# A change to a kernel

A Trainium2 kernel in raw Bass. Each change is traced through the code before it is run; then its result is given, and at the end why.

## The inputs

From the reference program:

~~~python
kernel_name = 'mk_decoder_postln_d4_seqx_r8_b44de6'
~~~

The reference program's inputs, by name, type and shape:

~~~text
x: float32 [4, 512, 128]
ctx_1024: float32 [4, 77, 128]
mask_1x1xSxS2_ik0: int32 [1, 1, 512, 77]
L0_attn_Wq: float32 [128, 128]
L0_attn_bq: float32 [128]
L0_attn_Wk: float32 [128, 128]
L0_attn_bk: float32 [128]
L0_attn_Wv: float32 [128, 128]
L0_attn_bv: float32 [128]
L0_attn_Wo: float32 [128, 128]
L0_attn_bo: float32 [128]
L0_xattn_Wk1: float32 [16, 128, 8]
L0_xattn_Wv1: float32 [16, 128, 8]
L0_xattn_Wq1: float32 [16, 128, 8]
L0_xattn_Wo1: float32 [128, 128]
L0_xattn_bo1: float32 [128]
L0_xattn_Wk2: float32 [16, 128, 8]
L0_xattn_Wv2: float32 [16, 128, 8]
L0_xattn_Wq2: float32 [16, 128, 8]
L0_xattn_Wo2: float32 [128, 128]
L0_xattn_bo2: float32 [128]
L0_xattn_Wf: float32 [128, 128]
L0_xattn_bf: float32 [128]
L0_xattn_g1: float32 [128]
L0_xattn_b1: float32 [128]
L0_xattn_g2: float32 [128]
L0_xattn_b2: float32 [128]
L0_xattn_g3: float32 [128]
L0_xattn_b3: float32 [128]
L0_ffn_w_int8: int32 [128, 128]
L0_ffn_weight_scale: float32 []
L0_ffn_bias: float32 [128]
L1_attn_Wq: float32 [128, 128]
L1_attn_bq: float32 [128]
L1_attn_Wk: float32 [128, 128]
L1_attn_bk: float32 [128]
L1_attn_Wv: float32 [128, 128]
L1_attn_bv: float32 [128]
L1_attn_Wo: float32 [128, 128]
L1_attn_bo: float32 [128]
L1_xattn_Wq: float32 [128, 128]
L1_xattn_bq: float32 [128]
L1_xattn_Wk: float32 [128, 128]
L1_xattn_bk: float32 [128]
L1_xattn_Wv: float32 [128, 128]
L1_xattn_bv: float32 [128]
L1_xattn_Wo: float32 [128, 128]
L1_xattn_bo: float32 [128]
L1_ffn_Wr: float32 [128, 8]
L1_ffn_br: float32 [8]
L1_ffn_W1: float32 [8, 128, 512]
L1_ffn_b1: float32 [8, 512]
L1_ffn_W2: float32 [8, 512, 128]
L1_ffn_b2: float32 [8, 128]
L2_attn_encoder_hidden_states: float32 [1, 256, 128]
L2_attn_scorer_logits: float32 [1, 256]
L2_attn_ln1_g: float32 [128]
L2_attn_ln1_b: float32 [128]
L2_attn_c_attn_w: float32 [128, 384]
L2_attn_c_attn_b: float32 [384]
L2_attn_attn_proj_w: float32 [128, 128]
L2_attn_attn_proj_b: float32 [128]
L2_attn_lnx_g: float32 [128]
L2_attn_lnx_b: float32 [128]
L2_attn_q_attn_w: float32 [128, 128]
L2_attn_q_attn_b: float32 [128]
L2_attn_x_kv_w: float32 [128, 256]
L2_attn_x_kv_b: float32 [256]
L2_attn_x_proj_w: float32 [128, 128]
L2_attn_x_proj_b: float32 [128]
L2_attn_ln2_g: float32 [128]
L2_attn_ln2_b: float32 [128]
L2_attn_fc_w: float32 [128, 512]
L2_attn_fc_b: float32 [512]
L2_attn_mlp_proj_w: float32 [512, 128]
L2_attn_mlp_proj_b: float32 [128]
L2_xattn_Wq: float32 [128, 128]
L2_xattn_bq: float32 [128]
L2_xattn_Wk: float32 [128, 128]
L2_xattn_bk: float32 [128]
L2_xattn_Wv: float32 [128, 128]
L2_xattn_bv: float32 [128]
L2_xattn_Wo: float32 [128, 128]
L2_xattn_bo: float32 [128]
L2_ffn_Wr: float32 [128, 16]
L2_ffn_br: float32 [16]
L2_ffn_W1: float32 [16, 128, 512]
L2_ffn_b1: float32 [16, 512]
L2_ffn_W2: float32 [16, 512, 128]
L2_ffn_b2: float32 [16, 128]
L3_attn_in_proj_weight: float32 [3072, 128]
L3_attn_in_proj_bias: float32 [3072]
L3_attn_out_proj_weight: float32 [128, 1024]
L3_attn_out_proj_bias: float32 [128]
L3_xattn_Wq: float32 [128, 128]
L3_xattn_bq: float32 [128]
L3_xattn_Wk: float32 [128, 128]
L3_xattn_bk: float32 [128]
L3_xattn_Wv: float32 [128, 128]
L3_xattn_bv: float32 [128]
L3_xattn_Wo: float32 [128, 128]
L3_xattn_bo: float32 [128]
L3_ffn_ws1: float32 [128, 128]
L3_ffn_bs1: float32 [128]
L3_ffn_ws2: float32 [128, 128]
L3_ffn_bs2: float32 [128]
L3_ffn_We1: float32 [31, 128, 128]
L3_ffn_Be1: float32 [31, 128]
L3_ffn_We2: float32 [31, 128, 128]
L3_ffn_Be2: float32 [31, 128]
L3_ffn_Wr: float32 [128, 31]
L3_ffn_br: float32 [31]
~~~

## The kernel

This version passes the check below. Parts that the changes do not touch are left out, as marked.

~~~python
from contextlib import ExitStack
import numpy as np
import concourse.bass as bass
from concourse import mybir
F32 = mybir.dt.float32
BF16 = mybir.dt.bfloat16
I32 = mybir.dt.int32
ALU = mybir.AluOpType
ACT = mybir.ActivationFunctionType
AX_X = mybir.AxisListType.X
P = 128
B, S, D = 4, 512, 128
QT = S // P
# ... lines 14 to 21 left out
HG = 4
# ... lines 23 to 50 left out
    at, out = 0, {}
# ... lines 52 to 63 left out
class Own:
    def __init__(self, eng, sem):
        self.eng, self.sem, self.n = eng, sem, 0
    def mark(self, ins):
        ins.then_inc(self.sem, 1)
        self.n += 1
    def wait(self):
        since(self.eng, self.sem, self.n)
# ... lines 72 to 115 left out
OPENS = ("q", "k", "v", "rq", "rk", "rows", "gather", "turn", "out", "back", "hidden", "logits", "ranks")
# ... lines 117 to 131 left out
class Plan:
    def __init__(self, chains, turns, routing):
        self.at = []
# ... lines 135 to 160 left out
    def light(self, job):
# ... lines 162 to 164 left out
        if job.kind in ("load", "unload"):
            self.put(t + 2.0 * u, "back", job)
# ... lines 167 to 214 left out
    def finish(self, job, t):
# ... lines 216 to 225 left out
        self.put(t + 1.0, "back", job)
# ... lines 227 to 316 left out
    def needs(self, item):
        task, x = item[0:2]
        job = x
        before = self.before.get(job)
# ... lines 321 to 423 left out
        if task == "back":
            return [] if job.kind in ("load", "unload") else [("post_c" if job.post == "tail" else "post_b", x)]
        if task == "back_evac":
            return [("back", x)]
# ... lines 428 to 536 left out
    def passes(self, item):
# ... lines 538 to 540 left out
        if task == "max":
            c, banks = x.job.att, x.job.att.max_steps[item[2]]
            bank, t = banks[item[3]], banks[0][0][0]
            if c.wide:
                half = (HG * x.g + bank[0][1]) // 8
                mask = P if c.masks == "causal" else max(2 - t, 0) * P if c.masks == "tril2" else 0
                return [(half, columns(c.keys_of[t]))] * len(bank) + [(half, columns(len(bank) * mask))] * (2 if mask else 0)
# ... lines 548 to 550 left out
        if task == "exp":
# ... lines 552 to 554 left out
            score = [(half, columns(S - c.first_q[k])) for half in halves]
# ... lines 556 to 563 left out
        return [("all", {"q": 0.9, "rq": 0.9, "rk": 0.9, "k": 0.05 + 0.85 * wide, "v": 0.1 + wide, "rows": 0.3, "gather": 0.6,
                         "turn": 0.6, "back": 0.6, "local": 2.3, "hidden": 0.9,
                         "logits": 0.8 * self.routing.span, "ranks": 0.3 * self.routing.span,
                         "out": 3.9 if task == "out" and x.kind == "mlp" else 1.2}[task])]
    def count(self):
        self.atts = [j for j in self.jobs if j.kind == "att"]
        self.before, last = {}, {}
# ... lines 571 to 576 left out
        after = self.after(items)
# ... lines 578 to 582 left out
        self.use, self.roots, rooted = {}, {}, 0
# ... lines 584 to 590 left out
        def ready(engine, item):
# ... lines 592 to 596 left out
            if item[0] == "root" and self.roots.get((item[1], item[2])) != rooted:
# ... lines 598 to 614 left out
        while any(waiting.values()):
# ... lines 616 to 646 left out
            if engine == "PE":
# ... lines 648 to 656 left out
                for where, length in self.passes(item):
                    length /= clock
                    new = "halves" if where in (0, 1) else where
                    before = max(half_free)
                    begin = max(issue, half_free[where] if new == "halves" else before)
                    if new != kind:
                        begin = max(begin, before + 0.1 / clock)
                    kind, issue, end = new, begin + 0.02, max(end, begin + length)
                    for half in (where,) if new == "halves" else (0, 1):
                        half_free[half] = begin + length
                    active += max(0.0, begin + length - max(before, begin))
                if end > at:
                    free[engine] = max(issue, max(half_free) - 0.25, (min(half_free) if kind == "halves" else end) - 0.05)
            elif engine == "SP" or task == "k_move":
                free[engine] = at + (1.3 if task == "rows_evac" and not x.job.att.wide else 0.65)
                ended["ISSUED", item] = free[engine]
                end = free[engine] + 1.8
            elif engine == "NONE":
                end = at
            else:
                end = at + self.length(engine, item)
                free[engine] = end
            ended[engine, item] = end
            closed = self.closes(item)
            if closed in bank_of and engine != "SP":
                bank_free[bank_of.pop(closed)] = (at + 0.75 if task == "post_a" else end) + 0.1
            if task in ("post_a", "quant_a"):
                self.roots[x, 1 if (x.kind == "quantized" and task == "post_a") else 0] = len(self.roots)
            if task == "post_b" and x.post == "tail":
                self.roots[x, 1] = len(self.roots)
            rooted += task == "root"
def build(nc, io):
    ctx = ExitStack()
    with ctx:
        def sb(name, shape, dt=F32):
            return ctx.enter_context(nc.sbuf_tensor(name, shape, dt))
        def ps(name, shape):
            return ctx.enter_context(nc.psum_tensor(name, shape, F32))
        pack = sb("pack", [P, PACK_W])
        rows = sb("rows", [3, ROW_W], BF16)
        def col(name, a=0, b=None):
            at, width = PACK_AT[name]
            return pack[:, at + a:at + (width if b is None else b)]
        def row(name):
            at, width = ROW_AT[name]
            return rows[:, at:at + width]
        ident = col("ident")
        ones = sb("ones", [3, P], BF16)
        ident_bf = sb("ident_bf", [P, 2, P], BF16)
        masks_bf = sb("masks_bf", [P, 2, 6 * P], BF16)
        ctx_mask_q = sb("ctx_mask_q", [P, QT * SC], BF16)
        ctx_mask_k = sb("ctx_mask_k", [P, S], BF16)
        zeros_bf = sb("zeros_bf", [3, S], BF16)
        w_q8 = sb("w_q8", [P, D])
        earlier_bf = sb("earlier_bf", [P, 2, P], BF16)
# ... lines 712 to 718 stand in the diff
        hres = sb("hres", [P, B, QT, D])
        ctxT = sb("ctxT", [P, B, SC])
        xT_flat = xT[:].rearrange("p u n -> p (u n)")
        xT_tiles = xT_flat.rearrange("p (c u n) -> p c u n", c=QT, u=B)
        xT_groups = xT_flat.rearrange("p (r u m) -> p r u m", u=B, m=32)
        q_stack = sb("q_stack", [P, Q_SLOTS, H // 2, S], BF16)
        k_stack = sb("k_stack", [P, K_SLOTS, H // 2, S], BF16)
        kc_stack = sb("kc_stack", [P, C_SLOTS, H // 2, SC], BF16)
        work = sb("work", [P, 4, S])
        q_full, k_full, q_tmp, k_tmp = (work[:, n, :] for n in range(4))
        q_parts = sb("q_parts", [P, 3, S], BF16)
        k_parts = sb("k_parts", [P, 3, S], BF16)
        values = sb("values", [P, K_SLOTS, QT, H, 32])
        c_values = sb("c_values", [P, C_SLOTS, 1, H, 32])
        o_raw = sb("o_raw", [P, S])
        probs = sb("probs", [P, 2, HG, S])
        maxima = sb("maxima", [P, 2, QT, H])
        max_parts = sb("max_parts", [P, 2, QT, 2 * H], BF16)
        max_rows = sb("max_rows", [2 * H, 2, S], BF16)
        recip = sb("recip", [P, QT * HG])
        ot = sb("ot", [P, QT, D])
        oT = sb("oT", [P, S])
        stats = sb("stats", [P, QT, 6])
        mean_var = sb("mean_var", [P, B, QT, 2])
        roots = sb("roots", [P, B, QT])
        half = sb("half", [P, QT])
        pool_t = sb("pool_t", [P, 2, QT])
        peak = sb("peak", [P, B, 2, QT])
        rstd = sb("rstd", [P, QT])
        var_eps = sb("var_eps", [P, QT])
        newton = sb("newton", [P, QT])
        logits = sb("logits", [P, QT, 32])
        rprobs = sb("rprobs", [P, QT, 32])
        picks_f = sb("picks_f", [P, K2, QT, E2])
        gates = sb("gates", [P, B, QT, 32])
        e_b2 = sb("e_b2", [32, 3, D])
        staged = sb("staged", [P, 2 * QT * RW])
        routing = sb("routing", [P, 320])
        ring = values[:].rearrange("p k t h e -> p (k t h e)")
        spare = k_stack[:].rearrange("p s h n -> p (s h n)").bitcast(F32)
        in_w = spare[:, 0:3 * LP]
        out_w = spare[:, 3 * LP:4 * LP].rearrange("p (j d) -> p j d", d=D)
        sum_heads = q_parts[:].rearrange("p a n -> p (a n)").bitcast(F32)[:, 0:8 * 32]
        outT3 = q_parts[:].rearrange("p a n -> p (a n)").bitcast(F32)[:, 8 * 32:8 * 32 + S]
        same_token = k_parts[:].rearrange("p a n -> p (a n)").bitcast(F32)[:, 0:32]
        hid = sb("hid", [P, FT1, S])
        psM = ps("psM", [P, 4, 512])
        psE = ps("psE", [P, 2, 512])
        psA = ps("psA", [P, 512])
        psB = ps("psB", [P, 512])
        loads = ctx.enter_context(nc.semaphore("loads"))
        pack_loaded = ctx.enter_context(nc.semaphore("pack_loaded"))
# ... lines 771 to 787 left out
        with Stage(nc, "cast", "zeroed", "halves_cast", "rolled", "row_parts", "own") as (
                block, cast, zeroed, halves_cast, rolled, row_parts, own):
            mask_q_i = work[:, 0, 0:QT * SC].bitcast(I32)
            mask_k_i = work[0:SC, 1, :].bitcast(I32)
            w_q8_i = work[:, 2, 0:D].bitcast(I32)
            mask_f = hres[:].rearrange("p u t d -> p (u t d)")[:, 0:6 * P]
            per = ROW_W // P
            row_f = work[:, 3, 0:per]
            row_high, row_mid, row_low = (work[:, 3, a:a + per // 2].bitcast(BF16) for a in (64, 128, 192))
            @block.sync
            def _(sp):
# ... lines 799 to 806 left out
                for b in range(B):
                    sp.dma_start(xt[:, b], io["x"].rearrange("b (t p) d -> p b t d", p=P)[:, b]).then_inc(loads, 16)
# ... lines 809 to 819 left out
            def _(pool):
# ... lines 821 to 830 left out
                nc.gpsimd.memset(half[:], -0.5)
# ... lines 832 to 844 left out
            def _(dve):
                me = Own(dve, own)
# ... lines 847 to 860 left out
                me.mark(nc.vector.tensor_tensor(row_f, row_f, row_high, ALU.subtract))
# ... lines 862 to 864 left out
                me.mark(nc.vector.tensor_tensor(row_low, row_f, row_mid, ALU.subtract))
                me.wait()
                dve.sem_inc(row_parts, 1)
        def inverse_root(me, y, v, t=None):
            n = v.shape[1]
            me.mark(nc.vector.tensor_scalar(y.bitcast(I32), v.bitcast(I32), -0.5, 1597463007.0, ALU.mult, ALU.add))
            me.wait()
            for _ in range(4):
                t = newton[:, 0:n] if t is None else t
                me.mark(nc.vector.scalar_tensor_tensor(out=t, in0=y, scalar=-0.5, in1=y, op0=ALU.mult, op1=ALU.mult))
                me.wait()
                me.mark(nc.vector.tensor_tensor(t, t, v, ALU.mult))
                me.wait()
                me.mark(nc.vector.scalar_tensor_tensor(out=y, in0=t, scalar=1.5, in1=y, op0=ALU.add, op1=ALU.mult))
                me.wait()
        def layer_norm(me, out, src, eps):
# ... lines 881 to 885 left out
            for t in range(n):
                me.mark(nc.vector.bn_aggr(mean_var[:, 0, t, :], stats[:, t, :]))
            me.wait()
            me.mark(nc.vector.tensor_scalar(var_eps[:, 0:n], mean_var[:, 0, 0:n, 1], eps, None, ALU.add))
            me.wait()
            inverse_root(me, rstd[:, 0:n], var_eps[:, 0:n])
            for t in range(n):
                me.mark(nc.vector.tensor_scalar(out[:, t, :], src[:, t, :], mean_var[:, 0, t, 0:1], rstd[:, t:t + 1],
                                                ALU.subtract, ALU.mult))
# ... lines 895 to 925 left out
        def parts(me, engine, src, tmp, out, n):
            me.mark(engine.tensor_copy(out[:, 0, 0:n], src[:, 0:n]))
            me.wait()
            me.mark(engine.tensor_tensor(tmp[:, 0:n], src[:, 0:n], out[:, 0, 0:n], ALU.subtract))
# ... lines 930 to 932 left out
            return engine.tensor_tensor(out[:, 2, 0:n], tmp[:, 0:n], out[:, 1, 0:n], ALU.subtract)
        class Routing:
            def __init__(self, li, n_exp, top, span, late):
# ... lines 936 to 962 left out
                if late:
                    hres_f = hres[:].rearrange("p u t d -> p (u t d)")
# ... lines 965 to 986 left out
            def stage_rows(self, me, k, u, j):
# ... lines 988 to 990 left out
                me.mark(nc.gpsimd.tensor_copy(to[:, :, 0:D], xt[:, u]))
# ... lines 992 to 1060 left out
            def place(self, me, k0, src, free):
# ... lines 1062 to 1069 left out
                me.mark(nc.vector.tensor_tensor(self.short, self.short, self.before, ALU.subtract))
                me.mark(nc.vector.tensor_tensor(self.before, self.before, counted, ALU.add))
                me.wait()
                me.mark(nc.vector.tensor_tensor(rank, src[:, 0:self.G * n].rearrange("p (t e) -> p t e", e=n),
                                                self.every(self.short), ALU.subtract))
                me.mark(nc.vector.tensor_scalar(self.gap, self.before, P / 2 - 0.5, 1.0 / P, ALU.add, ALU.mult))
                me.wait()
                me.eng.sem_inc(free, 1)
# ... lines 1078 to 1081 left out
                me.mark(nc.vector.tensor_tensor(self.new, self.gap, self.tiles, ALU.subtract))
                me.mark(nc.vector.tensor_tensor(inside(a), self.gap, self.tiles, ALU.subtract))
# ... lines 1084 to 1095 left out
                me.mark(nc.vector.tensor_tensor(self.begin, self.end, self.new, ALU.subtract))
# ... lines 1097 to 1100 left out
                if k0:
                    me.mark(nc.vector.tensor_tensor(self.gap, self.open_row, self.begin, ALU.subtract))
# ... lines 1103 to 1120 left out
            def list_pages(self, me, last):
# ... lines 1122 to 1134 left out
                else:
                    me.mark(nc.vector.scalar_tensor_tensor(out=self.gap, in0=self.end, scalar=float(P), in1=self.open_row,
                                                           op0=ALU.mult, op1=ALU.subtract))
# ... lines 1138 to 1155 left out
        def segment(plan, weights, meanwhile=None, rest_needed=False):
# ... lines 1157 to 1209 left out
            with Stage(nc, "max_scored", "max_taken", "exp_scored", "exp_taken", "pv_done", "x_full0", "x_full1",
# ... lines 1211 to 1270 left out
                def _(pe):
# ... lines 1272 to 1303 left out
                    for item in plan.order["PE"]:
# ... lines 1305 to 1399 left out
                        elif task == "q":
                            if plan.before[job]:
                                wait_freed(pe, plan.before[job], "back")
# ... lines 1403 to 1405 left out
                        elif task == "k":
                            if job.att.own_keys:
                                wait_freed(pe, plan.before[job], "back")
# ... lines 1409 to 1411 left out
                        elif task == "v":
                            c = job.att
                            if c.own_keys:
                                wait_freed(pe, plan.before[job], "back")
# ... lines 1416 to 1469 left out
                        elif task == "hidden":
                            f = item[2]
                            wait_freed(pe, plan.before[job], "back")
                            out, full = bank_x(job, "hidden", f)
                            nc.tensor.matmul(out[:, :], col("fc", f * P, (f + 1) * P), xT[:, job.u, :], start=True,
# ... lines 1475 to 1486 left out
                        elif task == "out":
                            if job.kind == "linear":
                                wait_freed(pe, plan.before[job], "back")
# ... lines 1490 to 1494 left out
                            else:
                                w, bias = weights[job.kind]
                                tokens_out(pe, out, xT[:, job.u], w, bias).then_inc(full, 1)
                        elif task == "logits":
                            n, G = routing.n, routing.G
                            for j in job.part:
                                wait_freed(pe, plan.before[j], "back")
# ... lines 1502 to 1505 left out
                            for g in range(G):
                                u, t = job.part[g // QT].u, g % QT
                                tokens = xT_tiles[:, t, u] if routing.late else xT[:, u, t * P:(t + 1) * P]
# ... lines 1509 to 1515 left out
                        elif task == "back":
                            if job.kind not in ("load", "unload"):
                                pe.wait_ge(turn_ready, turned_no[job])
                            out, full = bank_x(job, "back")
                            src = xT[:, job.u].rearrange("p (t n) -> p t n", n=P) if job.kind == "unload" else job.dest
                            turn(pe, out, src).then_inc(full, 1)
                @block.scalar
                def _(act):
                    for item in plan.order["ACT"]:
# ... lines 1525 to 1577 left out
                        elif task == "turn_evac" and job.kind == "quantized":
                            src, free = wait_full(act, job, "turn")
                            nc.scalar.copy(xT[:, job.u, :], src[:, :]).then_inc(free, 1)
# ... lines 1581 to 1585 left out
                        elif task == "gelu":
# ... lines 1587 to 1594 left out
                            act.sem_inc(gelu_done, 1)
                        elif task == "back_evac":
                            src, free = wait_full(act, job, "back")
                            if job.kind == "unload":
                                nc.scalar.copy(flat(xt[:, job.u]), src[:, :]).then_inc(free, 1)
                            elif job.affine:
                                g, b = (col(v) for v in job.affine)
                                nc.scalar.activation(xT[:, job.u, :], src[:, :], ACT.Identity, bias=b, scale=g)\
                                    .then_inc(free, 1)
                            else:
                                x_to = job.att.q(job.u) if job.att and job.att.q is x_tile_unit else xT[:, job.u, :]
                                nc.scalar.copy(x_to, src[:, :]).then_inc(free, 1)
                @block.vector
                def _(dve):
                    me = Own(dve, own_dve)
                    def measure(job, part, src):
                        n = plan.roots[job, part]
# ... lines 1612 to 1615 left out
                        for t in range(QT):
                            last = nc.vector.bn_aggr(mean_var[:, job.u, t, :], stats[:, t, :])
                        last.then_inc(stats_done, 1)
                    def normalise(job, part, out, src):
                        u = job.u
                        dve.wait_ge(root_done, plan.roots[job, part] + 1)
                        for t in range(QT):
                            me.mark(nc.vector.tensor_scalar(out[:, t, :], src[:, t, :], mean_var[:, u, t, 0:1],
                                                            roots[:, u, t:t + 1], ALU.subtract, ALU.mult))
                        me.wait()
# ... lines 1626 to 1634 left out
                    for item in plan.order["DVE"]:
# ... lines 1636 to 1691 left out
                        elif task == "split":
# ... lines 1693 to 1703 left out
                            nc.vector.tensor_tensor(low, top, high, ALU.subtract).then_inc(max_split, 1)
# ... lines 1705 to 1729 left out
                        elif task == "quant_a":
                            u = job.u
                            n = plan.roots[job, 0]
                            me.mark(nc.vector.tensor_tensor(flat(hres[:, u]), flat(xt[:, u]), flat(xt[:, u]), ALU.mult))
                            me.wait()
                            me.mark(nc.vector.tensor_reduce(peak[:, u, 0, :], hres[:, u], AX_X, ALU.add))
                            me.wait()
                            since(dve, stats_done, n)
                            nc.vector.tensor_scalar(mean_var[:, u, :, 1], peak[:, u, 0, :], 1.0 / D, None, ALU.mult)\
                                .then_inc(stats_done, 1)
                        elif task == "quant_b":
                            u = job.u
                            dve.wait_ge(root_done, plan.roots[job, 0] + 1)
                            quant_scale(me, u)
                        elif task == "quant_c":
                            quant_round(me, job.u)
                            dve.sem_inc(quant_ready, 1)
                        elif task == "post_a" and job.post == "norm":
                            measure(job, 0, xt[:, job.u])
                        elif task == "post_a":
# ... lines 1750 to 1752 left out
                            to = hres if job.post in ("inner", "inner2", "mlp") else yt
                            if job.post in ("std", "inner"):
                                nc.vector.tensor_tensor(flat(to[:, u]), src[:, :], flat(xt[:, u]), ALU.add).then_inc(free, 1)
                            elif job.post == "relu":
                                nc.vector.scalar_tensor_tensor(out=flat(yt[:, u]), in0=src[:, :], scalar=0.0,
                                                               in1=flat(xt[:, u]), op0=ALU.max, op1=ALU.add).then_inc(free, 1)
# ... lines 1759 to 1764 left out
                            else:
                                nc.vector.tensor_tensor(flat(hres[:, u]), src[:, :], flat(hres[:, u]), ALU.add)\
                                    .then_inc(free, 1)
                            wait_freed(dve, job, "out")
                            if job.post == "mlp":
                                me.mark(nc.vector.tensor_tensor(flat(yt[:, u]), flat(hres[:, u]), flat(xt[:, u]), ALU.add))
# ... lines 1771 to 1773 left out
                        elif task == "post_b":
                            u = job.u
                            part = 1 if job.kind == "quantized" else 0
                            src = {"norm": xt, "inner": hres, "inner2": hres}.get(job.post, yt)
                            to = xt if job.post in ("std", "mlp") else yt
                            normalise(job, part, to[:, u], src[:, u])
                            if job.post == "twice":
                                gain_shift(yt[:, u], "g2", "b2")
                            if job.post == "tail":
                                gain_shift(yt[:, u], "g3", "b3")
                                me.mark(nc.vector.tensor_tensor(flat(yt[:, u]), flat(yt[:, u]), flat(xt[:, u]), ALU.add))
                                me.wait()
                                measure(job, 1, yt[:, u])
                            else:
                                dve.sem_inc(turn_ready, 1)
                        elif task == "pick_a":
# ... lines 1790 to 1796 left out
                            me.mark(nc.vector.tensor_tensor(routing.grid(routing.lg), src, routing.each(routing.peak),
                                                            ALU.subtract))
                            me.wait()
                            dve.sem_inc(free, 1)
                            dve.sem_inc(route_shifted, 1)
                        elif task == "pick_b":
# ... lines 1803 to 1805 left out
                            dve.sem_inc(route_picked, 1)
                        elif task == "slots":
                            src, free = wait_full(dve, job, "ranks")
                            routing.place(me, route_at[job.part[0]], src, free)
                            dve.sem_inc(route_placed, 1)
# ... lines 1811 to 1813 left out
                        elif task == "post_c":
                            normalise(job, 1, xt[:, job.u], yt[:, job.u])
                            dve.sem_inc(turn_ready, 1)
                @block.gpsimd
                def _(pool):
                    me = Own(pool, own_pool)
                    q_before = k_before = None
                    for item in plan.order["POOL"]:
# ... lines 1822 to 1852 left out
                        elif task == "label":
# ... lines 1854 to 1856 left out
                            pool.sem_inc(route_labelled, 1)
# ... lines 1858 to 1862 left out
                        elif task == "root":
                            part = item[2]
                            u, n = job.u, plan.roots[job, part]
                            eps = 1e-6 if job.post in ("relu", "twice", "tail") and part == 0 or (
                                job.kind == "quantized" and part == 0) else 1e-5
                            v, t, y = pool_t[:, 0, :], pool_t[:, 1, :], roots[:, u, :]
# ... lines 1869 to 1871 left out
                            me.mark(nc.gpsimd.tensor_scalar(v, mean_var[:, u, :, 1], eps, None, ALU.add))
                            me.wait()
                            me.mark(nc.gpsimd.tensor_tensor(y, v, half[:], ALU.pow))
# ... lines 1875 to 1906 left out
        def quant_scale(me, u):
            q, y = hres[:, u], yt[:, u]
            b, a = peak[:, u, 0, :], peak[:, u, 1, :]
            for t in range(QT):
                me.mark(nc.vector.tensor_scalar(y[:, t, :], xt[:, u, t, :], roots[:, u, t:t + 1], None, ALU.mult))
# ... lines 1912 to 1915 left out
            me.mark(nc.vector.tensor_reduce(b, q, AX_X, ALU.max))
            me.wait()
            me.mark(nc.vector.tensor_scalar(b, b, 1e-5, None, ALU.max))
            me.wait()
            me.mark(nc.vector.reciprocal(b, b))
            me.wait()
            me.mark(nc.vector.tensor_scalar(b, b, 127.0, None, ALU.mult))
            me.wait()
            me.mark(nc.vector.reciprocal(a, b))
            me.wait()
        def quant_round(me, u):
            q, y = hres[:, u], yt[:, u]
            for t in range(QT):
                me.mark(nc.vector.tensor_scalar(q[:, t, :], y[:, t, :], peak[:, u, 0, t:t + 1], 12582912.0,
                                                ALU.mult, ALU.add))
            me.wait()
            me.mark(nc.vector.tensor_scalar(flat(q), flat(q), -12582912.0, 127.0, ALU.add, ALU.min))
            me.wait()
            me.mark(nc.vector.tensor_scalar(flat(q), flat(q), -128.0, None, ALU.max))
            me.wait()
            for t in range(QT):
                me.mark(nc.vector.scalar_tensor_tensor(out=q[:, t, :], in0=q[:, t, :], scalar=peak[:, u, 1, t:t + 1],
                                                       in1=y[:, t, :], op0=ALU.mult, op1=ALU.subtract))
            me.wait()
            me.mark(nc.vector.tensor_tensor(flat(y), flat(y), flat(q), ALU.add))
            me.wait()
        def routed_experts(routing, weights, ft=FT1, ahead=None, shared=False, grouped=False):
            li, n_exp, top = routing.li, routing.n, routing.top
            NT = pages(n_exp, top)
            WIDE = 2 * ft * P + ft
            W_SLOTS, X_SLOTS, Y_SLOTS, AHEAD = 5, 12, 5, 5
            func = ACT.Gelu if shared else ACT.Relu
            act_f = range(0, (ft + 1) // 2)
            dve_f = range((ft + 1) // 2, ft)
            sorted_x, (placed, *y_sent) = sorted_rows[li - 1], scatters[li - 1]
            by_token = nc.dram_tensor(f"by_token{li}", ((1 + top) * B * S, D), F32, kind="Internal").ap()
            def words(tile, a, *shape):
                n = int(np.prod(shape))
                names = " ".join("abc"[0:len(shape)])
                sizes = {k: v for k, v in zip("abc", shape)}
                return tile[:, a:a + n].rearrange(f"p ({names}) -> p {names}", **sizes)
            probs_f = probs[:].rearrange("p a h s -> p (a h s)")
            hid_f, work_f = (t[:].rearrange("p a s -> p (a s)") for t in (hid, work))
            flat_q = q_stack[:].rearrange("p s h n -> p (s h n)").bitcast(F32)
            late = 2 * WIDE
            if shared:
                *w_slot, w_shared = (flat_q[:, WIDE * n:WIDE * (n + 1)] for n in range(W_SLOTS + 1))
                gatesT = work[0:32]
            else:
                w_slot = [hid_f[:, 0:WIDE], work_f[:, 0:WIDE], ring[:, late:late + WIDE], ring[:, 0:WIDE],
                          ring[:, WIDE:2 * WIDE]]
                gatesT = words(flat_q, 0, B, S)[0:32] if grouped else xT[0:32]
            hidden = words(probs_f, 0, 2, ft, P)
            x_turned = words(probs_f, 2 * ft * P, 2, P)
            y_out = words(probs_f, 2 * ft * P + 2 * P, Y_SLOTS, D)
            x_in = words(probs_f, 2 * ft * P + 2 * P + Y_SLOTS * D, X_SLOTS, RW)
            back = [[hres[:, u], xT[:, u].rearrange("p (t d) -> p t d", d=D),
                     work[:, u].rearrange("p (t d) -> p t d", d=D)][0:top] for u in range(B)]
            gated = n_exp + shared
            turned_at = {4 + 8 * u: u for u in range(B if shared else 0)}
            shared_at = {i + 1: u for i, u in turned_at.items()}
            biased_at = {i + 3: u for i, u in turned_at.items()}
            summed_at = {i + 4: u for i, u in turned_at.items()}
            with Stage(nc, "g_full", "g_taken", "b_full", "b_taken", "w_loaded0", "w_loaded1", "w_loaded2", "w_loaded3",
                       "w_loaded4", "x_loaded0", "x_loaded1", "x_loaded2", "x_loaded3", "x_loaded4",
                       "x_loaded5", "x_loaded6", "x_loaded7", "x_loaded8", "x_loaded9", "x_loaded10", "x_loaded11",
# ... lines 1982 to 1995 stand in the diff
                y_back = [y_back0, y_back1, y_back2, y_back3]
                def wait_loaded(eng, sems, i):
                    eng.wait_ge(sems[i % len(sems)], 16 * (i // len(sems) + 1))
                @block.sync
                def _(sp):
                    for i in range(NT):
                        e = sp.value_load(routing.owner_i[i:i + 1, 0:1], min_val=0, max_val=n_exp - 1)
                        since(sp, down, i - W_SLOTS + 1)
                        if i == 2:
                            sp.wait_ge(placed, 16 * B * QT * top)
                        sp.dma_start(w_slot[i % W_SLOTS], io[weights][bass.ds(e, 1)].rearrange("o p w -> p (o w)"))\
                            .then_inc(w_loaded[i % W_SLOTS], 16)
                        if shared and i == W_SLOTS - 1:
                            sp.dma_start(w_shared, io[weights][n_exp]).then_inc(s_loaded, 16)
                    if shared:
                        sp.wait_ge(b_taken, B)
                    for i in range(NT - Y_SLOTS, NT):
                        wait_loaded(sp, y_sent, i)
                    for u in range(B):
                        for j in range(top):
                            first = (1 + j) * B * S + u * S
                            sp.dma_start(back[u][j], by_token[first:first + S, :].rearrange("(t p) d -> p t d", p=P))\
                                .then_inc(y_back[u], 16)
                    if shared:
                        for u in range(B):
                            sp.wait_ge(x_done, u + 1)
                            sp.dma_start(io["out"].rearrange("b (t p) d -> p b t d", p=P)[:, u], xt[:, u])\
                                .then_inc(stored, 16)
                        sp.wait_ge(stored, 16 * B)
                @block.tensor
                def _(pe):
                    b_bank = [psM[:, 3, :], psM[:, 3, :]] if shared else [psE[:, 0, :], psE[:, 1, :]]
                    g_bank = [psM[:, 3 if shared else u, :] for u in range(B)]
                    def turn_gates(u):
                        if shared:
                            since(pe, b_taken, u)
                        for t in range(QT):
                            last = nc.tensor.transpose(g_bank[u][0:gated, t * P:(t + 1) * P], gates[:, u, t, 0:gated], ident)
                        last.then_inc(g_full, 1)
                    def shared_up(u):
                        pe.wait_ge(s_loaded, 16)
                        since(pe, s_taken, u)
                        nc.tensor.matmul(psM[:, 1, :], w_shared[:, 0:P], x_tile_unit(u), start=True, stop=True)\
                            .then_inc(s_full, 1)
                    def add_bias(u):
                        pe.wait_ge(g_taken, u + 1)
                        if shared:
                            pe.wait_ge(s_taken, u + 1)
                        since(pe, b_taken, u - 1)
                        for t in range(QT):
                            tokens = slice(t * P, (t + 1) * P)
                            last = nc.tensor.matmul(b_bank[u % 2][:, tokens], gatesT[0:gated, u, tokens],
# ... lines 2048 to 2100 left out
                    for u in range(0 if shared else B):
                        pe.wait_ge(x_done, u + 1)
                        since(pe, x_free, u - 1)
                        turn(pe, psE[:, u % 2, :], xt[:, u]).then_inc(x_full, 1)
                @block.scalar
                def _(act):
# ... lines 2107 to 2131 left out
                            last = nc.scalar.activation(hidden[:, i % 2, f, :], psM[:, 2 * (i % 2), f * P:(f + 1) * P],
                                                        func, bias=w_slot[i % W_SLOTS][:, 2 * ft * P + f:2 * ft * P + f + 1])
                        last.then_inc(act_h, 1)
                        if i - 1 in turned_at:
                            gates_turned(turned_at[i - 1])
                        if i - 1 in shared_at:
                            u = shared_at[i - 1]
                            act.wait_ge(s_full, u + 1)
                            nc.scalar.activation(hid[:, u, :], psM[:, 1, :], func, bias=w_shared[:, 2 * P:2 * P + 1])\
                                .then_inc(s_taken, 1)
                    for u in range(0 if shared else B):
                        gates_turned(u)
                    for u in range(0 if shared else B):
                        act.wait_ge(x_full, u + 1)
                        if grouped:
                            nc.scalar.copy(xT_groups[:, :, u, :], psE[:, u % 2, :].rearrange("p (r m) -> p r m", m=32))\
                                .then_inc(x_free, 1)
                        else:
                            nc.scalar.copy(xT[:, u, :], psE[:, u % 2, :]).then_inc(x_free, 1)
                @block.vector
                def _(dve):
                    me = Own(dve, own)
                    def sum_bias(u):
                        dve.wait_ge(b_full, u + 1)
                        nc.vector.scalar_tensor_tensor(out=flat(yt[:, u]), in0=flat(xt[:, u]), scalar=2.0 if shared else 1.0,
                                                       in1=psM[:, 3, :] if shared else psE[:, u % 2, :],
                                                       op0=ALU.mult, op1=ALU.add).then_inc(b_taken, 1)
                    def finished(i):
                        dve.wait_ge(down, i + 1)
                        if i >= Y_SLOTS:
                            wait_loaded(dve, y_sent, i - Y_SLOTS)
                        me.mark(nc.vector.tensor_scalar(y_slot[:, i % Y_SLOTS, :],
                                                        x_in[:, i % X_SLOTS, D + 1:D + 2].bitcast(I32),
                                                        col("ids", i % (B * QT), i % (B * QT) + 1), None, ALU.max))
                        me.wait()
                        nc.vector.tensor_scalar(y_out[:, i % Y_SLOTS], (psA, psB)[i % 2][:, 0:D],
                                                x_in[:, i % X_SLOTS, D:D + 1], None, ALU.mult).then_inc(y_ready, 1)
                    for i in range(NT):
                        if dve_f:
                            dve.wait_ge(uv_full, i + 1)
                            since(dve, down, i - 1)
                        for f in dve_f:
                            last = nc.vector.tensor_scalar(hidden[:, i % 2, f, :],
                                                           psM[:, 2 * (i % 2) + 1, (f - 2) * P:(f - 1) * P],
                                                           w_slot[i % W_SLOTS][:, 2 * ft * P + f:2 * ft * P + f + 1], 0.0,
                                                           ALU.add, ALU.max)
                            if f == dve_f[-1]:
                                last.then_inc(dve_h, 1)
                        if i >= 1:
                            finished(i - 1)
                        if i in summed_at:
                            sum_bias(summed_at[i])
                    finished(NT - 1)
# ... lines 2185 to 2190 stand in the diff
                        me.wait()
                        for j in range(1, top):
                            me.mark(nc.vector.tensor_tensor(hres[:, u], hres[:, u], back[u][j], ALU.add))
                            me.wait()
                        for t in range(QT):
                            me.mark(nc.vector.bn_stats(stats[:, t, :], hres[:, u, t, :]))
                        me.wait()
# ... lines 2198 to 2216 stand in the diff
                        routing.scatter(B - routing.span, i)
                    for i in range(NT):
                        pool.wait_ge(y_ready, i + 1)
# ... lines 2220 to 2225 stand in the diff
            nc.scalar.dma_start(sum_heads, io["sum_heads"]).then_inc(loads3, 16)
            nc.scalar.dma_start(same_token, io["same_token"]).then_inc(loads3, 16)
        def x_tile_unit(u):
            return xT_tiles[:, :, u, :]
        def group_order():
            order = []
            def put(*item):
                order.append(item)
            def pair(n):
                return divmod(n, 8)
            last = 8 * QT
            for b in range(-13, last + 6):
                f = b + 10
                if b % 8 == 7 and 0 <= b + 1 < last:
                    put("turn_p", (b + 1) // 8)
                if 0 <= b < last:
                    put("expand", *pair(b))
                if b % 8 == 6 and 0 <= b + 2 < last:
                    put("shift", (b + 2) // 8)
                    put("exp", (b + 2) // 8)
                if 0 <= f + 1 < last:
                    put("product", *pair(f + 1))
                if 0 <= b - 1 < last:
                    put("value", *pair(b - 1))
                    put("lift", *pair(b - 1))
                if 0 <= f + 3 < last:
                    put("q", *pair(f + 3))
                    put("k", *pair(f + 3))
                if 0 <= b + 4 < last:
                    put("v", *pair(b + 4))
                if 0 <= b - 3 < last:
                    put("out", *pair(b - 3))
                if 0 <= f < last:
                    put("score", *pair(f))
                if b % 8 == 6 and 0 <= b + 2 < last:
                    put("share", (b + 2) // 8)
                if b >= 10 and b % 8 in (2, 3, 4, 5):
                    put(("outT", "turn", "norm", "back")[b % 8 - 2], b // 8 - 1)
            return order
        def group_attention():
            order = group_order()
            banks, used = {}, [0, 0]
            for item in order:
                if item[0] in ("q", "k", "v", "turn", "back"):
                    b = len(banks) % 2
                    banks[item] = (b, used[b])
                    used[b] += 1
            flat_q = q_stack[:].rearrange("p s h n -> p (s h n)").bitcast(F32)
            q3 = flat_q[:, 0:4096].rearrange("p (j s n) -> p j s n", j=8, s=B)
            p3 = flat_q[:, 4096:5120].rearrange("p (r n) -> p r n", r=2)
            k3 = ring[:, 0:4096].rearrange("p (j s n) -> p j s n", j=8, s=B)
            v3 = probs[:].rearrange("p a h s -> p (a h s)").rearrange("p (g f) -> p g f", g=4)
            products = [work[:].rearrange("p a (t n) -> p a t n", t=B), hid[:].rearrange("p a (t n) -> p a t n", t=B)]
            own_keys = [half_of[:].rearrange("p s t d -> p (s t d)")[:, a:a + 1024] for half_of in (yt, hres) for a in (0, 1024)]
# ... lines 2280 to 2283 left out
            with Stage(nc, "e_full0", "e_full1", "e_free0", "e_free1", "multiplied", "scored", "shifted", "exped",
                       "shared", "turned_p", "expanded", "valued", "lifted", "projected", "out_taken", "normed", "own") as (
                           block, e_full0, e_full1, e_free0, e_free1, multiplied, scored, shifted, exped,
                           shared, turned_p, expanded, valued, lifted, projected, out_taken, normed, own):
# ... lines 2288 to 2296 left out
                def _(pe):
# ... lines 2298 to 2302 left out
                    for item in order:
# ... lines 2304 to 2354 left out
                        elif task == "back":
                            pe.wait_ge(normed, c + 1)
                            out, full = bank_e(*item)
                            turn(pe, out, xt[:, :, c, :]).then_inc(full, 1)
                @block.scalar
                def _(act):
                    for item in order:
# ... lines 2362 to 2389 left out
                        elif task == "back":
# ... lines 2391 to 2394 left out
                def _(dve):
                    me = Own(dve, own)
                    for item in order:
# ... lines 2398 to 2406 left out
                        elif task == "shift":
# ... lines 2408 to 2414 left out
                            nc.vector.tensor_tensor(by_key, scores.rearrange("p t (g m) -> p t g m", g=G3),
                                                    peak3.rearrange("p (g m) -> p g m", g=G3).unsqueeze(1)
                                                    .to_broadcast([P, B, G3, M3]), ALU.subtract).then_inc(shifted, 1)
# ... lines 2418 to 2438 left out
                        elif task == "norm":
                            src, free = wait_full(dve, "turn", c)
                            tokens = xt[:, :, c, :]
# ... lines 2442 to 2445 left out
                            dve.sem_inc(normed, 1)
# ... lines 2447 to 2451 left out
        x_unit = lambda u: xT[:, u, :]
# ... lines 2453 to 2465 left out
        segment(Plan([[
            Job("load", u, dest=xt[:, u]),
            Job("att", u, L0a, "std", xt[:, u], ahead=u == 0),
            Job("att", u, L0s, "relu", yt[:, u], ("g1", "b1")),
            Job("att", u, L0c, "twice", yt[:, u]),
            Job("linear", u, post="tail", dest=xt[:, u]),
            Job("quantized", u, post="std", dest=xt[:, u]),
            Job("att", u, L1a, "std", xt[:, u], ahead=u == 0),
            Job("att", u, L1c, "std", xt[:, u]),
# ... lines 2475 to 2477 left out
        segment(Plan([[
# ... lines 2479 to 2481 left out
            Job("mlp", u, post="mlp", dest=xt[:, u]),
            Job("att", u, L2x, "std", xt[:, u]),
            Job("route", u),
        ] for u in range(B)], [0, 1, 2, 3, 0, 1, 2, 3, 1, 0, 2, 3], to2), linear)
        routed_experts(to2, "experts2", ahead=load_group_weights, grouped=True)
        group_attention()
        segment(Plan([[
            Job("att", u, L3c, "std", xt[:, u], ahead=True),
# ... lines 2490 to 2609 left out
~~~

## The check

Each version is built for the chip and then run in the instruction-level simulator with its race detector on. The run must end, and the outputs must be finite and agree with the reference within bounds. A version can fail by a data race, a semaphore race, a deadlock, NaN or inf, wrong values, a read of memory that it has not written, or a refusal by the build. The simulator fills memory that was never written with NaN and refuses most reads of bytes that still belong to an earlier tile.

## Change 1, to the kernel above

~~~diff
--- before.py
+++ after.py
@@ -712,7 +712,6 @@
         picked_bf = sb("picked_bf", [P, (B * QT + 1) * E2], BF16)
         slot_i = sb("slot_i", [P, K3, B * QT], I32)
         y_slot = sb("y_slot", [P, 5, 1], I32)
-        picked_var = sb("picked_var", [P, 3, B * QT])
         xt = sb("xt", [P, B, QT, D])
         xT = sb("xT", [P, B, S])
         yt = sb("yt", [P, B, QT, D])
@@ -1982,14 +1981,14 @@
                        "t_full", "t_taken", "ua_full", "uv_full",
                        "act_h", "dve_h", "down", "y_ready", "y_back0", "y_back1",
                        "y_back2", "y_back3", "x_done", "x_full", "x_free", "s_loaded", "s_full", "s_taken", "stored",
-                       "own") as (
+                       "measured", "rooted", "own", "own_pool4") as (
                            block, g_full, g_taken, b_full, b_taken, w_loaded0, w_loaded1, w_loaded2, w_loaded3,
                            w_loaded4, x_loaded0, x_loaded1, x_loaded2, x_loaded3, x_loaded4,
                            x_loaded5, x_loaded6, x_loaded7, x_loaded8, x_loaded9, x_loaded10, x_loaded11,
                            t_full, t_taken, ua_full, uv_full,
                            act_h, dve_h, down, y_ready, y_back0, y_back1,
                            y_back2, y_back3, x_done, x_full, x_free, s_loaded, s_full, s_taken, stored,
-                           own):
+                           measured, rooted, own, own_pool4):
                 w_loaded = [w_loaded0, w_loaded1, w_loaded2, w_loaded3, w_loaded4]
                 x_loaded = [x_loaded0, x_loaded1, x_loaded2, x_loaded3, x_loaded4, x_loaded5, x_loaded6,
                             x_loaded7, x_loaded8, x_loaded9, x_loaded10, x_loaded11]
@@ -2185,6 +2184,13 @@
                     for u in range(0 if shared else B):
                         sum_bias(u)
                     dve.wait_ge(b_taken, B)
+                    def normalise(u):
+                        dve.wait_ge(rooted, u + 1)
+                        for t in range(QT):
+                            me.mark(nc.vector.tensor_scalar(xt[:, u, t, :], hres[:, u, t, :], mean_var[:, u, t, 0:1],
+                                                            roots[:, u, t:t + 1], ALU.subtract, ALU.mult))
+                        me.wait()
+                        dve.sem_inc(x_done, 1)
                     for u in range(B):
                         dve.wait_ge(y_back[u], 16 * top)
                         me.mark(nc.vector.tensor_tensor(flat(hres[:, u]), flat(hres[:, u]), flat(yt[:, u]), ALU.add))
@@ -2198,19 +2204,10 @@
                         for t in range(QT):
                             me.mark(nc.vector.bn_aggr(mean_var[:, u, t, :], stats[:, t, :]))
                         me.wait()
-                    variance = picked_var[:, 0, :]
-                    inverse = picked_var[:, 1, :]
-                    me.mark(nc.vector.tensor_scalar(variance, mean_var[:].rearrange("p u t m -> p (u t) m")[:, :, 1], 1e-5,
-                                                    None, ALU.add))
-                    me.wait()
-                    inverse_root(me, inverse, variance, picked_var[:, 2, :])
-                    for u in range(B):
-                        for t in range(QT):
-                            g = u * QT + t
-                            me.mark(nc.vector.tensor_scalar(xt[:, u, t, :], hres[:, u, t, :], mean_var[:, u, t, 0:1],
-                                                            inverse[:, g:g + 1], ALU.subtract, ALU.mult))
-                        me.wait()
-                        dve.sem_inc(x_done, 1)
+                        dve.sem_inc(measured, 1)
+                        if u:
+                            normalise(u - 1)
+                    normalise(B - 1)
                 @block.gpsimd
                 def _(pool):
                     for i in range(routing.G * top):
@@ -2220,6 +2217,24 @@
                         nc.gpsimd.indirect_dma_start(
                             by_token, bass.IndirectOffsetOnAxis(ap=y_slot[:, i % Y_SLOTS, :], axis=0),
                             y_out[:, i % Y_SLOTS], None).then_inc(y_sent[i % Y_SLOTS], 16)
+                    me = Own(pool, own_pool4)
+                    for u in range(B):
+                        v, t, y = pool_t[:, 0, :], pool_t[:, 1, :], roots[:, u, :]
+                        pool.wait_ge(measured, u + 1)
+                        me.wait()
+                        me.mark(nc.gpsimd.tensor_scalar(v, mean_var[:, u, :, 1], 1e-5, None, ALU.add))
+                        me.wait()
+                        me.mark(nc.gpsimd.tensor_tensor(y, v, half[:], ALU.pow))
+                        me.wait()
+                        me.mark(nc.gpsimd.tensor_tensor(t, y, y, ALU.mult))
+                        me.wait()
+                        me.mark(nc.gpsimd.tensor_tensor(t, t, v, ALU.mult))
+                        me.wait()
+                        me.mark(nc.gpsimd.tensor_scalar(t, t, -0.5, 1.5, ALU.mult, ALU.add))
+                        me.wait()
+                        me.mark(nc.gpsimd.tensor_tensor(y, y, t, ALU.mult))
+                        me.wait()
+                        pool.sem_inc(rooted, 1)
         def load_group_weights():
             nc.scalar.dma_start(in_w, io["in_w"]).then_inc(loads3, 16)
             nc.scalar.dma_start(out_w, io["out_w"]).then_inc(loads3, 16)
~~~

### Trace

1. The hunks, in order.
- Hunk 1 removes the SBUF tensor `picked_var` [128, 3, 16].
- Hunk 2 adds the semaphores `measured`, `rooted` and `own_pool4` to the Stage of `routed_experts`.
- Hunk 3 adds `normalise(u)` on DVE. It waits on `rooted`, reads `hres`, `mean_var` and `roots[:, u, t]`, writes `xt[:, u]`, and increments `x_done`.
- Hunk 4 removes the variance add, `inverse_root` and the final normalise loop. It adds `sem_inc(measured, 1)` per u and calls `normalise(u - 1)` in the loop, then `normalise(B - 1)`.
- Hunk 5 adds a Pool loop after the indirect DMAs. It waits on `measured`, reads `mean_var[:, u, :, 1]` and `half`, writes `pool_t` and `roots[:, u, :]`, and increments `rooted`.

2. Hunk 1. Is `picked_var` still named anywhere? Its printed uses, `variance`, `inverse` and `picked_var[:, 2, :]`, all go with hunk 4. Later tensors move down by 3·16·4 = 192 bytes, a multiple of 32, so space only shrinks.

3. Hunk 2. The tail of the name list reads `"stored", "measured", "rooted", "own", "own_pool4"`, and the tuple reads `stored, measured, rooted, own, own_pool4`. The order matches.
- Count in this Stage: 4 + 5 + 12 + 4 + 4 + 4 + 3 + 4 + 1 = 41 before, 44 after.
- The Trainium skill, "Trainium Kernel Development and Optimization", gives 256 semaphores per core.
- The `Stage` class, and any limit or clearing it applies, is left out.

4. DVE order, with B = 4: measure 0, inc `measured` (1); measure 1, inc (2), `normalise(0)` waits `rooted` ≥ 1; measure 2, inc (3), `normalise(1)` waits ≥ 2; measure 3, inc (4), `normalise(2)` waits ≥ 3; `normalise(3)` waits ≥ 4. Pool trip u waits `measured` ≥ u+1 and raises `rooted` to u+1. Every DVE wait on `rooted` ≥ u+1 comes after DVE's increment of `measured` to u+2, or to 4 for u = 3, so these two semaphores form no cycle.

5. Is there a cycle through the rest? Pool reaches the new loop after issuing its NT indirect DMAs, each gated by `y_ready`. DVE raises `y_ready` in `finished`, before the measuring loop. `y_back[u]` needs SP, which waits on `y_sent` from those same DMAs, issued before Pool blocks on `measured`.
- `x_done` still reaches 1, 2, 3, 4 in the order u = 0..3.
- Could an earlier `x_done` stall something? PE's `turn` waits `x_done` and `x_free`. ACT raises `x_free` after `x_full`. None of these feeds back into DVE.

6. `x_done` now rises before DVE has finished measuring the later units, which the old code never allowed. What do its consumers overwrite?
- `normalise(0)` runs after measure 1 and before measures 2 and 3.
- On `x_done` = 1, PE runs `turn(pe, psE[:, 0, :], xt[:, 0])`. The previous readers of `psE` are the `sum_bias` calls, closed by `dve.wait_ge(b_taken, B)` ahead of every `normalise`.
- ACT then copies out of `psE` into `xT`. In the plain branch it writes `xT[:, u, :]`, while `back[u][1]` is `xT[:, u]` rearranged. For u = 0, the DMA into `xT[:, 0]` and DVE's read of it precede `x_done` = 1, so that branch is ordered unit by unit.

7. The grouped branch differs: `nc.scalar.copy(xT_groups[:, :, u, :], psE[...])`.
- `xT_groups = xT_flat.rearrange("p (r u m) -> p r u m", u=B, m=32)` gives r = 2048/128 = 16.
- For u = 0 the copy writes flat columns r·128 + 0..31 for r = 0..15: 0–31, 128–159, and so on up to 1920–1951.
- Columns 1024–1535 are `xT[:, 2]` and 1536–2047 are `xT[:, 3]`. So r = 8..11 lands in `back[2][1]` and r = 12..15 in `back[3][1]`.
- The call `routed_experts(to2, "experts2", ahead=load_group_weights, grouped=True)` takes this branch, with `shared` False.

8. Does `back[u]` contain the `xT` entry in that call? It is cut by `[0:top]`, so it does when `top` ≥ 2. The construction of `to2` is left out. The printed lines show `K2` and `K3` as pick counts, three entries in `back`, and `gatesT = words(flat_q, 0, B, S)[0:32] if grouped else xT[0:32]`. None of these fixes `top` for `to2`. The finding below holds for `top` ≥ 2; with `top` = 1 the overlap does not arise.

9. With `top` ≥ 2, the accesses to `xT[:, 2]` include:
- SP's `dma_start(back[2][1], ...)`, completing on `y_back[2]`;
- DVE's `tensor_tensor(hres[:, u], hres[:, u], back[u][j], ALU.add)` at u = 2;
- ACT's copy for u = 0.

ACT's copy waits `x_full` ≥ 1, which follows PE's wait on `x_done` ≥ 1, which follows `normalise(0)`. At that point DVE has waited only on `y_back[0]` and `y_back[1]`. SP issues the DMAs on `y_back[2]` and `y_back[3]` after those, so those waits say nothing about them. ACT's write is thus unordered against both DMA writes, and against DVE's reads at u = 2 and 3, which wait for nothing from ACT. The removed block carried no semaphore wait for this. Its position did the work: all four measures, with their `me.wait()`, came before the first `x_done`. That ordering is gone.

10. `mean_var` and `stats`. `bn_aggr` into `mean_var[:, u]` is followed by `me.wait()` and then `sem_inc(measured, 1)`, so Pool reads finished data. DVE's next writes go to `mean_var[:, u+1]`, a disjoint slice. `stats` reuse is covered by the same `me.wait()`.

11. `roots` and `pool_t`. Each Pool instruction is followed by `me.wait()`, and `rooted` rises after the last one. DVE reads `roots[:, u]` behind `rooted` ≥ u+1 while Pool writes `roots[:, u+1]`. `v` is written before it is read on each trip, and `t` likewise. The first `me.wait()` has n = 0 and goes to `since`, whose body is left out. `half` is written by `nc.gpsimd.memset(half[:], -0.5)` in the first Stage.

12. Legality and values. All Pool operands are SBUF float32 of shape [128, 4], so Pool touches no PSUM. y = v^(-0.5) is followed by y·(1.5 − 0.5·v·y²), one Newton step for the inverse root, with eps 1e-5 as before. v ≥ 1e-5 keeps it finite.

13. The shared call. `x_done` there gates SP's store of `xt[:, u]`, which later DVE work does not write again. `normalise(u)` writes only its own unit, after `b_taken` ≥ B.

14. Weighing. The semaphores count correctly, no cycle appears, and the operands are legal. The fault found is in steps 7 to 9: in the grouped call, ACT's interleaved copy into `xT_groups[:, :, 0, :]` has no ordering against the DMA writes and DVE reads of `xT[:, 2]` and `xT[:, 3]`, and the copy for u = 1 has none against those of `xT[:, 3]`. The missing edge is present on every schedule, so the race detector should report it before any wrong output is compared. It depends on `top` ≥ 2 for `to2`, which is not printed. The forecast is a data race.

Verdict before the run: it fails with a data race (chance of passing: 12 in 100).

### Result

The version failed with a data race.

~~~text
RaceCondition: Single-core race (core 0)
WRITE(xT) without proper synchronization with prior op READ(xT) which is DVE instruction #2668, but this WRITE is only synchronized with DVE instructions through #2666.
Prior Instruction I-29528 : DVE TensorTensor wait:S[own]>=72 out=[dt.float32@hres_set+1024:[[2048, 128], [1, 512]]] in=[dt.float32@hres_set+1024:[[2048, 128], [1, 512]], dt.float32@xT_set+1024:[[2048, 128], [1, 512]]] op=AluOpType.add  update:S[own]++1
Current Instruction I-29052 : ACT TensorCopy wait:S[x_full]>=1 out=[dt.float32@xT_set:[[2048, 128], [128, 16], [1, 32]]] in=[dt.float32@psE_set:[[1024, 128], [1, 512]]]  update:S[x_free]++1
~~~

## Trying a fix

Step 9 found it: the prior DVE read at `xT_set+1024` is the add for u = 2, instruction #2668; the current ACT write, [128, 16] by [1, 32], is the grouped copy for u = 0, ordered only through #2666. It must wait for all four measures.

~~~diff
--- before.py
+++ after.py
@@ -2144,4 +2144,5 @@
                         act.wait_ge(x_full, u + 1)
                         if grouped:
+                            act.wait_ge(measured, B)
                             nc.scalar.copy(xT_groups[:, :, u, :], psE[:, u % 2, :].rearrange("p (r m) -> p r m", m=32))\
                                 .then_inc(x_free, 1)
~~~

`measured` reaches B only after DVE has waited on every `y_back[u]` and finished every add, so both the DMA writes and the DVE reads of `xT` precede the grouped copies. DVE and Pool need nothing from these copies while measuring, so the wait closes no cycle. The plain branch is already ordered per unit. The remaining risk is a second fault in left-out lines or an error in the new root values. Chance of passing: 87 in 100.

The patched version passed the check.

The pass confirms that `act.wait_ge(measured, B)` orders the grouped copies after every DVE add and every awaited `y_back` DMA; it was not run on a chip. This is a cure, for `top` = 2 or 3. It gives up overlapping those copies with measuring. "It must wait for all four measures" is too strong: the adds for all units would do, without the `bn_stats` and `bn_aggr` after them. No other place needs mending in the printed lines.

## Why change 1 failed

The rule, from the message: a write needs a chain of semaphores and program order from an earlier read of the same bytes on another engine. The chain here runs through `x_done` and `x_full`. Before the change it covered the adds of all units only because of its position: the first `dve.sem_inc(x_done, 1)` followed all four measuring trips.

A chip is exposed too: the Trainium skill, "Trainium Architecture — The Big Picture", says engines synchronize only through semaphores, so ACT could overwrite expert rows before DVE adds them (not run).

The trace in hindsight. Step 7 found the overlap and step 9 decided it. Step 8 rested on the left-out construction of `to2`; the read of `xT` in the message settles `top` ≥ 2. Steps 3 and 11 rested on the left-out `Stage` and `since`; the patched version keeps that code, which settles those doubts in the simulator only. Step 9's second fault, ACT's write against the DMAs into `xT[:, 2]` and `xT[:, 3]`, is not in the message; the patched version orders it as well, since DVE waits on each `y_back[u]` before it raises `measured` to B.

To carry over. When a change moves a "done" increment from after a loop into the loop, list every byte the released consumers read or write, expanding rearranged views such as `xT_groups`. Compare the bytes they write with what later trips still read, write or receive by DMA, and the bytes they read with what later trips still write or receive. Each overlap needs an ordering, and one wait can give it to several.
